# First full kernel for the DLRM tower: gathers, a three-layer compressed interaction network in 16 looped chunks, and the top MLP, with hand-written semaphores

A Trainium2 kernel in raw Bass, reviewed for correctness before it was run.

## The reference

~~~python
import numpy as np
import jax
import jax.numpy as jnp
def _softmax(x, axis=-1):
    return jax.nn.softmax(x, axis=axis)
def _gelu(x):
    return jax.nn.gelu(x, approximate=True)
def _silu(x):
    return jax.nn.silu(x)
def _sigmoid(x):
    return jax.nn.sigmoid(x)
def _layernorm(x, axis=-1, eps=1e-05):
    m = jnp.mean(x, axis=axis, keepdims=True)
    v = jnp.var(x, axis=axis, keepdims=True)
    return (x - m) / jnp.sqrt(v + eps)
def _scatter_add(tgt, idx, src, axis=0):
    return tgt.at[idx].add(src)
def _segment_sum(src, seg, n):
    return jax.ops.segment_sum(src, seg, n)
kernel_name = 'mk_dlrm_tower_d1_rec_r8_ad249d'
def setup_inputs(seed: int=0):
    np.random.seed(seed)
    _w = jnp.asarray
    def _rec_inputs():
        import jax
        import jax.numpy as jnp
        _tk = jax.random.key(seed)
        dense_ctx = jax.random.normal(jax.random.fold_in(_tk, 190), (512, 16), jnp.float32)
        ids = jnp.stack([jax.random.randint(jax.random.fold_in(_tk, 200 + f), (512,), 0, v, jnp.int32) for f, v in enumerate([1000, 1250, 1250, 1250, 12500, 12500, 125000, 1000, 1000, 12500, 125000, 1000, 1250, 12500, 1000, 12500, 1000, 12500, 12500, 1000, 125000, 1000, 12500, 125000, 1000, 125000, 12500, 125000, 125000, 1250, 125000, 1000, 1000, 1000, 12500, 12500, 125000, 125000, 12500])], axis=1)
        tbl_0 = 0.05 * jax.random.normal(jax.random.fold_in(_tk, 500 + 0), (1000, 16), jnp.float32)
        tbl_1 = 0.05 * jax.random.normal(jax.random.fold_in(_tk, 500 + 1), (1250, 16), jnp.float32)
        tbl_2 = 0.05 * jax.random.normal(jax.random.fold_in(_tk, 500 + 2), (1250, 16), jnp.float32)
        tbl_3 = 0.05 * jax.random.normal(jax.random.fold_in(_tk, 500 + 3), (1250, 16), jnp.float32)
        tbl_4 = 0.05 * jax.random.normal(jax.random.fold_in(_tk, 500 + 4), (12500, 16), jnp.float32)
        tbl_5 = 0.05 * jax.random.normal(jax.random.fold_in(_tk, 500 + 5), (12500, 16), jnp.float32)
        tbl_6 = 0.05 * jax.random.normal(jax.random.fold_in(_tk, 500 + 6), (125000, 16), jnp.float32)
        tbl_7 = 0.05 * jax.random.normal(jax.random.fold_in(_tk, 500 + 7), (1000, 16), jnp.float32)
        tbl_8 = 0.05 * jax.random.normal(jax.random.fold_in(_tk, 500 + 8), (1000, 16), jnp.float32)
        tbl_9 = 0.05 * jax.random.normal(jax.random.fold_in(_tk, 500 + 9), (12500, 16), jnp.float32)
        tbl_10 = 0.05 * jax.random.normal(jax.random.fold_in(_tk, 500 + 10), (125000, 16), jnp.float32)
        tbl_11 = 0.05 * jax.random.normal(jax.random.fold_in(_tk, 500 + 11), (1000, 16), jnp.float32)
        tbl_12 = 0.05 * jax.random.normal(jax.random.fold_in(_tk, 500 + 12), (1250, 16), jnp.float32)
        tbl_13 = 0.05 * jax.random.normal(jax.random.fold_in(_tk, 500 + 13), (12500, 16), jnp.float32)
        tbl_14 = 0.05 * jax.random.normal(jax.random.fold_in(_tk, 500 + 14), (1000, 16), jnp.float32)
        tbl_15 = 0.05 * jax.random.normal(jax.random.fold_in(_tk, 500 + 15), (12500, 16), jnp.float32)
        tbl_16 = 0.05 * jax.random.normal(jax.random.fold_in(_tk, 500 + 16), (1000, 16), jnp.float32)
        tbl_17 = 0.05 * jax.random.normal(jax.random.fold_in(_tk, 500 + 17), (12500, 16), jnp.float32)
        tbl_18 = 0.05 * jax.random.normal(jax.random.fold_in(_tk, 500 + 18), (12500, 16), jnp.float32)
        tbl_19 = 0.05 * jax.random.normal(jax.random.fold_in(_tk, 500 + 19), (1000, 16), jnp.float32)
        tbl_20 = 0.05 * jax.random.normal(jax.random.fold_in(_tk, 500 + 20), (125000, 16), jnp.float32)
        tbl_21 = 0.05 * jax.random.normal(jax.random.fold_in(_tk, 500 + 21), (1000, 16), jnp.float32)
        tbl_22 = 0.05 * jax.random.normal(jax.random.fold_in(_tk, 500 + 22), (12500, 16), jnp.float32)
        tbl_23 = 0.05 * jax.random.normal(jax.random.fold_in(_tk, 500 + 23), (125000, 16), jnp.float32)
        tbl_24 = 0.05 * jax.random.normal(jax.random.fold_in(_tk, 500 + 24), (1000, 16), jnp.float32)
        tbl_25 = 0.05 * jax.random.normal(jax.random.fold_in(_tk, 500 + 25), (125000, 16), jnp.float32)
        tbl_26 = 0.05 * jax.random.normal(jax.random.fold_in(_tk, 500 + 26), (12500, 16), jnp.float32)
        tbl_27 = 0.05 * jax.random.normal(jax.random.fold_in(_tk, 500 + 27), (125000, 16), jnp.float32)
        tbl_28 = 0.05 * jax.random.normal(jax.random.fold_in(_tk, 500 + 28), (125000, 16), jnp.float32)
        tbl_29 = 0.05 * jax.random.normal(jax.random.fold_in(_tk, 500 + 29), (1250, 16), jnp.float32)
        tbl_30 = 0.05 * jax.random.normal(jax.random.fold_in(_tk, 500 + 30), (125000, 16), jnp.float32)
        tbl_31 = 0.05 * jax.random.normal(jax.random.fold_in(_tk, 500 + 31), (1000, 16), jnp.float32)
        tbl_32 = 0.05 * jax.random.normal(jax.random.fold_in(_tk, 500 + 32), (1000, 16), jnp.float32)
        tbl_33 = 0.05 * jax.random.normal(jax.random.fold_in(_tk, 500 + 33), (1000, 16), jnp.float32)
        tbl_34 = 0.05 * jax.random.normal(jax.random.fold_in(_tk, 500 + 34), (12500, 16), jnp.float32)
        tbl_35 = 0.05 * jax.random.normal(jax.random.fold_in(_tk, 500 + 35), (12500, 16), jnp.float32)
        tbl_36 = 0.05 * jax.random.normal(jax.random.fold_in(_tk, 500 + 36), (125000, 16), jnp.float32)
        tbl_37 = 0.05 * jax.random.normal(jax.random.fold_in(_tk, 500 + 37), (125000, 16), jnp.float32)
        tbl_38 = 0.05 * jax.random.normal(jax.random.fold_in(_tk, 500 + 38), (12500, 16), jnp.float32)
        _rk = jax.random.fold_in(_tk, 7)
        W_top1 = 0.05 * jax.random.normal(jax.random.fold_in(_tk, 801), (400, 512), jnp.float32)
        W_top2 = 0.0441942 * jax.random.normal(jax.random.fold_in(_tk, 802), (512, 256), jnp.float32)
        W_top3 = 0.0625 * jax.random.normal(jax.random.fold_in(_tk, 803), (256, 1), jnp.float32)
        b_top1 = jnp.zeros((512,), jnp.float32)
        b_top2 = jnp.zeros((256,), jnp.float32)
        return (dense_ctx, ids, tbl_0, tbl_1, tbl_2, tbl_3, tbl_4, tbl_5, tbl_6, tbl_7, tbl_8, tbl_9, tbl_10, tbl_11, tbl_12, tbl_13, tbl_14, tbl_15, tbl_16, tbl_17, tbl_18, tbl_19, tbl_20, tbl_21, tbl_22, tbl_23, tbl_24, tbl_25, tbl_26, tbl_27, tbl_28, tbl_29, tbl_30, tbl_31, tbl_32, tbl_33, tbl_34, tbl_35, tbl_36, tbl_37, tbl_38, W_top1, b_top1, W_top2, b_top2, W_top3)
    dense_ctx, ids, tbl_0, tbl_1, tbl_2, tbl_3, tbl_4, tbl_5, tbl_6, tbl_7, tbl_8, tbl_9, tbl_10, tbl_11, tbl_12, tbl_13, tbl_14, tbl_15, tbl_16, tbl_17, tbl_18, tbl_19, tbl_20, tbl_21, tbl_22, tbl_23, tbl_24, tbl_25, tbl_26, tbl_27, tbl_28, tbl_29, tbl_30, tbl_31, tbl_32, tbl_33, tbl_34, tbl_35, tbl_36, tbl_37, tbl_38, W_top1, b_top1, W_top2, b_top2, W_top3 = _rec_inputs()
    def _L0_rec_setup():
        import jax, jax.numpy as jnp
        import numpy as np
        B, F0, D = (256, 39, 16)
        CROSS = [128, 128, 128]
        key = jax.random.key(seed)
        k0, k1, k2, k3 = jax.random.split(key, 4)
        inputs = jax.random.normal(k0, (B, F0, D), dtype=jnp.float32)
        f0 = jax.random.normal(k1, (F0 * F0, CROSS[0]), dtype=jnp.float32) * 0.05
        f1 = jax.random.normal(k2, (CROSS[0] * F0, CROSS[1]), dtype=jnp.float32) * 0.05
        f2 = jax.random.normal(k3, (CROSS[1] * F0, CROSS[2]), dtype=jnp.float32) * 0.05
        return {'inputs': inputs, 'f0': f0, 'f1': f1, 'f2': f2}
    _L0_rec_all = _L0_rec_setup()
    _L0_rec_in = {k: v for k, v in _L0_rec_all.items() if k in ('f0', 'f1', 'f2')}
    del _L0_rec_all
    return {'dense_ctx': dense_ctx, 'ids': ids, 'tbl_0': tbl_0, 'tbl_1': tbl_1, 'tbl_2': tbl_2, 'tbl_3': tbl_3, 'tbl_4': tbl_4, 'tbl_5': tbl_5, 'tbl_6': tbl_6, 'tbl_7': tbl_7, 'tbl_8': tbl_8, 'tbl_9': tbl_9, 'tbl_10': tbl_10, 'tbl_11': tbl_11, 'tbl_12': tbl_12, 'tbl_13': tbl_13, 'tbl_14': tbl_14, 'tbl_15': tbl_15, 'tbl_16': tbl_16, 'tbl_17': tbl_17, 'tbl_18': tbl_18, 'tbl_19': tbl_19, 'tbl_20': tbl_20, 'tbl_21': tbl_21, 'tbl_22': tbl_22, 'tbl_23': tbl_23, 'tbl_24': tbl_24, 'tbl_25': tbl_25, 'tbl_26': tbl_26, 'tbl_27': tbl_27, 'tbl_28': tbl_28, 'tbl_29': tbl_29, 'tbl_30': tbl_30, 'tbl_31': tbl_31, 'tbl_32': tbl_32, 'tbl_33': tbl_33, 'tbl_34': tbl_34, 'tbl_35': tbl_35, 'tbl_36': tbl_36, 'tbl_37': tbl_37, 'tbl_38': tbl_38, 'W_top1': W_top1, 'b_top1': b_top1, 'W_top2': W_top2, 'b_top2': b_top2, 'W_top3': W_top3, 'L0_rec_f0': _L0_rec_in['f0'], 'L0_rec_f1': _L0_rec_in['f1'], 'L0_rec_f2': _L0_rec_in['f2']}
def reference(dense_ctx, ids, tbl_0, tbl_1, tbl_2, tbl_3, tbl_4, tbl_5, tbl_6, tbl_7, tbl_8, tbl_9, tbl_10, tbl_11, tbl_12, tbl_13, tbl_14, tbl_15, tbl_16, tbl_17, tbl_18, tbl_19, tbl_20, tbl_21, tbl_22, tbl_23, tbl_24, tbl_25, tbl_26, tbl_27, tbl_28, tbl_29, tbl_30, tbl_31, tbl_32, tbl_33, tbl_34, tbl_35, tbl_36, tbl_37, tbl_38, W_top1, b_top1, W_top2, b_top2, W_top3, L0_rec_f0, L0_rec_f1, L0_rec_f2):
    import jax
    import jax.numpy as jnp
    def _L0_rec_ref(inputs, f0, f1, f2):
        import jax, jax.numpy as jnp
        import numpy as np
        B, F0, D = (256, 39, 16)
        CROSS = [128, 128, 128]
        filters = [f0, f1, f2]
        x0 = inputs
        xk = inputs
        outs = []
        for W in filters:
            b, f, d = x0.shape
            g = xk.shape[1]
            z = jnp.einsum('bfd,bgd->bfgd', x0, xk).reshape(b, f * g, d)
            cur = jnp.einsum('bpd,pm->bmd', z, W)
            outs.append(cur)
            xk = cur
        result = jnp.concatenate(outs, axis=1)
        return jnp.sum(result, axis=-1)
    e = jnp.stack([tbl_0[ids[:, 0]], tbl_1[ids[:, 1]], tbl_2[ids[:, 2]], tbl_3[ids[:, 3]], tbl_4[ids[:, 4]], tbl_5[ids[:, 5]], tbl_6[ids[:, 6]], tbl_7[ids[:, 7]], tbl_8[ids[:, 8]], tbl_9[ids[:, 9]], tbl_10[ids[:, 10]], tbl_11[ids[:, 11]], tbl_12[ids[:, 12]], tbl_13[ids[:, 13]], tbl_14[ids[:, 14]], tbl_15[ids[:, 15]], tbl_16[ids[:, 16]], tbl_17[ids[:, 17]], tbl_18[ids[:, 18]], tbl_19[ids[:, 19]], tbl_20[ids[:, 20]], tbl_21[ids[:, 21]], tbl_22[ids[:, 22]], tbl_23[ids[:, 23]], tbl_24[ids[:, 24]], tbl_25[ids[:, 25]], tbl_26[ids[:, 26]], tbl_27[ids[:, 27]], tbl_28[ids[:, 28]], tbl_29[ids[:, 29]], tbl_30[ids[:, 30]], tbl_31[ids[:, 31]], tbl_32[ids[:, 32]], tbl_33[ids[:, 33]], tbl_34[ids[:, 34]], tbl_35[ids[:, 35]], tbl_36[ids[:, 36]], tbl_37[ids[:, 37]], tbl_38[ids[:, 38]]], axis=1)
    z = _L0_rec_ref(e, L0_rec_f0, L0_rec_f1, L0_rec_f2)
    z = z.reshape(z.shape[0], -1)
    h = jnp.concatenate([z, dense_ctx], axis=1)
    h = jnp.maximum(h @ W_top1 + b_top1, 0.0)
    h = jnp.maximum(h @ W_top2 + b_top2, 0.0)
    y = h @ W_top3
    return y
_drawn_inputs = setup_inputs
def setup_inputs(seed=0):
    import zlib
    import numpy as np
    out = dict(_drawn_inputs(seed))
    spreads = {'b_top1': (0.0, 0.586), 'b_top2': (0.0, 0.1)}
    factors = {'tbl_0': 4.465,
     'tbl_1': 5.157,
     'tbl_2': 4.69,
     'tbl_3': 4.831,
     'tbl_4': 4.785,
     'tbl_5': 4.99,
     'tbl_6': 4.453,
     'tbl_7': 4.655,
     'tbl_8': 5.021,
     'tbl_9': 4.594,
     'tbl_10': 4.89,
     'tbl_11': 4.736,
     'tbl_12': 4.361,
     'tbl_13': 4.266,
     'tbl_14': 4.722,
     'tbl_15': 4.883,
     'tbl_16': 5.204,
     'tbl_17': 4.89,
     'tbl_18': 5.016,
     'tbl_19': 4.581,
     'tbl_20': 5.102,
     'tbl_21': 4.823,
     'tbl_22': 4.381,
     'tbl_23': 5.137,
     'tbl_24': 4.33,
     'tbl_25': 4.488,
     'tbl_26': 4.835,
     'tbl_27': 4.767,
     'tbl_28': 4.489,
     'tbl_29': 4.806,
     'tbl_30': 5.005,
     'tbl_31': 4.52,
     'tbl_32': 4.811,
     'tbl_33': 4.824,
     'tbl_34': 4.534,
     'tbl_35': 4.757,
     'tbl_36': 4.97,
     'tbl_37': 4.886,
     'tbl_38': 5.263,
     'L0_rec_f1': 5.247,
     'L0_rec_f2': 8.0}
    for name, (base, spread) in spreads.items():
        noise = np.random.default_rng([zlib.crc32(name.encode()), seed]).standard_normal(out[name].shape)
        drawn = base * np.exp(spread * noise) if base else spread * noise
        out[name] = jnp.asarray(drawn.astype(out[name].dtype))
    for name, factor in factors.items():
        out[name] = (out[name] * factor).astype(out[name].dtype)
    return out
~~~

## The kernel

A first version; none has passed the check yet.

The kernel gathers 39 embeddings per sample, splits each fp32 value into three bf16 parts, and transposes them so that selector matmuls can rebuild exact fp32 patterns in PSUM. Layer 0 uses the symmetry of the pair products (20 cyclic shifts instead of 39 × 39 pairs). Layer 1 multiplies field patterns by a copy of x1 spread through DRAM. Layer 2 is needed only summed over d, so it becomes a Gram matrix `g_sum` followed by 39 matmuls. The chunks are software-pipelined in `over_chunks`, and the top MLP reuses the SBUF and PSUM of the main loop.

~~~python
from contextlib import ExitStack
import concourse.bass as bass
import numpy as np
from concourse import mybir
F32 = mybir.dt.float32
BF16 = mybir.dt.bfloat16
I32 = mybir.dt.int32
ALU = mybir.AluOpType
ACT = mybir.ActivationFunctionType
AX_X = mybir.AxisListType.X
P = 128
BATCH = 512
FIELDS = 39
D = 16
MAPS = 128
PARTS = 3
PF = PARTS * FIELDS
GROUPS = BATCH // P
CB = 32
CHUNKS = BATCH // CB
PER_GROUP = P // CB
N = CB * D
SHIFTS = (FIELDS + 1) // 2
PER_TILE = 3
T0 = -(-SHIFTS // PER_TILE)
FI, GJ = 10, 4
FQ, GQ = P // 32, P // GJ
SB = 8
SUBS = CB // SB
FG = FIELDS + 1
H1, H2 = 512, 256
ITEMS0 = T0 + 2
ITEMS = T0 + 1 + FI
def tile_rows(t):
    return FIELDS * min(PER_TILE, SHIFTS - PER_TILE * t)
def build_program(nc, a):
    w1_rows = a["L0_rec_f1"].rearrange("(f q j) m -> f q (j m)", f=FIELDS, j=GJ)
    w2_rows = a["L0_rec_f2"].rearrange("(f g) m -> g f m", f=FIELDS)
    x1_dram = nc.dram_tensor("x1_dram", [CHUNKS, MAPS, N], F32, kind="Internal").ap()
    with ExitStack() as ctx:
        def sb(name, shape, dt=F32):
            return ctx.enter_context(nc.sbuf_tensor(name, shape, dt))
        def bank(name, shape, dt=F32):
            return ctx.enter_context(nc.psum_tensor(name, shape, dt))
        def sem(name):
            return ctx.enter_context(nc.semaphore(name))
        sel_field = sb("sel_field", [PF, FI, P], BF16)
        sel_shift = sb("sel_shift", [PF, T0 + 1, PER_TILE * FIELDS], BF16)
        sel_sum = sb("sel_sum", [PF, FIELDS], BF16)
        ident_b = sb("ident_b", [P, P], BF16)
        ident = sb("ident", [P, P])
        mask = sb("mask", [P, SB])
        w0 = sb("w0", [PER_TILE * FIELDS, T0, MAPS])
        w1 = sb("w1", [P, FI, GJ, MAPS])
        w2 = sb("w2", [P, FIELDS, MAPS])
        ids = sb("ids_sb", [P, GROUPS, FIELDS], I32)
        emb = sb("emb", [P, 2, FIELDS, D])
        emb_parts = sb("emb_parts", [P, D, PF], BF16)
        x0_parts = sb("x0_parts", [PF, CHUNKS * SUBS, D, SB], BF16)
        x0_thrice = sb("x0_thrice", [PER_TILE * FIELDS, N])
        z0 = sb("z0", [PER_TILE * FIELDS, 2, N])
        x1 = sb("x1", [MAPS, N])
        x1_pat = sb("x1_pat", [P, 2, GJ, N])
        z1 = sb("z1", [P, 2, GJ, N])
        x2 = sb("x2", [MAPS, SUBS, D * SB])
        x2_t = sb("x2_t", [P, SUBS, MAPS])
        x0_diag = sb("x0_diag", [P, SUBS, SB, FG])
        g_sum = sb("g_sum", [MAPS, FG, BATCH])
        out0 = sb("out0", [MAPS, BATCH])
        dense = sb("dense_sb", [P, GROUPS, D])
        dense_t = sb("dense_t", [D, BATCH])
        bias1 = sb("bias1", [P, H1 // P])
        bias2 = sb("bias2", [P, H2 // P])
        wt3 = sb("wt3", [P, H2 // P])
        wt1 = x1_pat[:, 0, 0:3, :]
        wt1_dense = x1_pat[0:D, 0, 3, :]
        wt2 = x1_pat[:, 1, 0:2, :].rearrange("p a (k n) -> p (a k) n", k=2)
        h1 = z1[:, 0, :, :]
        h2 = z1[:, 1, 0:2, :]
        out2 = z1[:, 1, 2, :]
        y = z1[0:1, 1, 3, :]
        w0_mirror = z1[0:PER_TILE * FIELDS, 1, 0:2, :].rearrange("p a (t m) -> p (a t) m", m=MAPS)[:, 0:T0, :]
        pat = bank("pat", [P, 2, N])
        acc1 = bank("acc1", [MAPS, N])
        acc0 = bank("acc0", [MAPS, N])
        x0t_ps = bank("x0t_ps", [P, N])
        x2t_ps = bank("x2t_ps", [P, SUBS, MAPS])
        wide = bank("wide", [P, 2, N])
        x0_t = x0t_ps[:, 0:SUBS * FIELDS].rearrange("p (s f) -> p s f", s=SUBS)
        h1_bank = [pat[:, 0, :], pat[:, 1, :], acc0[:], x0t_ps[:]]
        y_bank = x2t_ps[0:1, :, :].rearrange("o s m -> o (s m)")
        parts_t = wide[:, :, :].bitcast(BF16).rearrange("p a (d b) -> p (a d) b", b=P)
        consts_in = sem("consts_in")
        w0_in = sem("w0_in")
        w1_in = sem("w1_in")
        w2_in = sem("w2_in")
        dense_in = sem("dense_in")
        top_in = sem("top_in")
        small_in = sem("small_in")
        ids_in = sem("ids_in")
        gathered = [sem(f"gathered{n}") for n in range(2)]
        split_step = sem("split_step")
        parts_turned = sem("parts_turned")
        parts_kept = sem("parts_kept")
        w0_ready = sem("w0_ready")
        w1_pad = sem("w1_pad")
        mask_set = sem("mask_set")
        dense_turned = sem("dense_turned")
        dense_kept = sem("dense_kept")
        pat_ready = sem("pat_ready")
        thrice_ready = sem("thrice_ready")
        z0_ready = sem("z0_ready")
        l0_step = sem("l0_step")
        x1_ready = sem("x1_ready")
        x1_stored = sem("x1_stored")
        x1_pat_in = sem("x1_pat_in")
        out0_ready = sem("out0_ready")
        z1_ready = sem("z1_ready")
        l1_step = sem("l1_step")
        x2_ready = sem("x2_ready")
        x2_turned = sem("x2_turned")
        x2t_ready = sem("x2t_ready")
        x0t_ready = sem("x0t_ready")
        diag_ready = sem("diag_ready")
        g_ready = sem("g_ready")
        g_kept = sem("g_kept")
        out2_done = sem("out2_done")
        out2_ready = sem("out2_ready")
        h1_done = sem("h1_done")
        h1_ready = sem("h1_ready")
        h2_done = sem("h2_done")
        h2_ready = sem("h2_ready")
        y_done = sem("y_done")
        y_ready = sem("y_ready")
        y_out = sem("y_out")
        def at_least(eng, s, value):
            if not isinstance(value, int) or value > 0:
                eng.wait_ge(s, value)
        def is_first(c):
            return isinstance(c, int) and c == 0
        def over_chunks(eng, body, prepare):
            body(0, False, 1)
            with eng.Fori(0, GROUPS - 1) as t:
                prepare(t + 1)
                with eng.Fori(0, PER_GROUP) as q:
                    body(t * PER_GROUP + q + 1, False, t + 2)
            with eng.Fori(CHUNKS - PER_GROUP + 1, CHUNKS - 1) as c:
                body(c, False, GROUPS)
            body(CHUNKS - 1, True, GROUPS)
        def order(last):
            fields = [("field", i + 1) for i in range(FI - 1 if last else FI)]
            if last:
                return fields
            found = []
            for i, field in enumerate(fields):
                found.append(field)
                if i == 0:
                    found.append(("thrice", 0))
                found += [("shift", t) for t in range(2 * i, min(2 * i + 2, T0))]
            return found
        def pattern_ready(eng, c, last, what):
            n = order(last).index(what)
            at_least(eng, pat_ready, c * ITEMS + ITEMS0 + n + 1)
            return n % 2
        block = ctx.enter_context(nc.Block())
        @block.sync
        def _(sp):
            sp.dma_start(ids[:], a["ids"].rearrange("(t p) f -> p t f", p=P)).then_inc(ids_in, 16)
            for dst, name in ((ident_b, "ident_b"), (sel_shift, "sel_shift"), (sel_field, "sel_field"),
                              (sel_sum, "sel_sum"), (ident, "ident"), (mask, "mask")):
                sp.dma_start(dst[:], a[name]).then_inc(consts_in, 16)
            sp.dma_start(w0[:], a["w0_upper"]).then_inc(w0_in, 16)
            sp.dma_start(w0_mirror, a["w0_lower"]).then_inc(w0_in, 16)
            sp.dma_start(dense[:], a["dense_ctx"].rearrange("(t p) d -> p t d", p=P)).then_inc(dense_in, 16)
            for fq in range(FQ):
                fields = min(FI, FIELDS - FI * fq)
                sp.dma_start(w1[32 * fq:32 * fq + 32, 0:fields, :, :].rearrange("p f j m -> p f (j m)"),
                             w1_rows[FI * fq:FI * fq + fields, :, :].rearrange("f q n -> q f n")).then_inc(w1_in, 16)
            sp.dma_start(w2[:], w2_rows).then_inc(w2_in, 16)
            with nc.allow_non_contiguous_dma(reason="a few hundred words"):
                sp.dma_start(bias1[:], a["b_top1"].rearrange("(k p) -> p k", p=P)).then_inc(small_in, 16)
                sp.dma_start(bias2[:], a["b_top2"].rearrange("(k p) -> p k", p=P)).then_inc(small_in, 16)
                sp.dma_start(wt3[:], a["W_top3"].rearrange("(k p) o -> p (k o)", p=P)).then_inc(small_in, 16)
            def spread(c):
                at_least(sp, x1_ready, c + 1)
                sp.dma_start(x1_dram[c], x1[:]).then_inc(x1_stored, 16)
                at_least(sp, x1_stored, 16 * c + 16)
                if not (isinstance(c, int) and c < 2):
                    at_least(sp, z1_ready, FI * c - FI)
                for fq in range(FQ):
                    sp.dma_start(x1_pat[32 * fq:32 * fq + 32, c % 2, :, :].rearrange("q j n -> q (j n)"),
                                 x1_dram[c].rearrange("(q j) n -> q (j n)", j=GJ)).then_inc(x1_pat_in, 16)
            spread(0)
            spread(1)
            with sp.Fori(2, CHUNKS) as c:
                spread(c)
            sp.wait_ge(z1_ready, FI * CHUNKS)
            sp.dma_start(wt1, a["W_top1"][0:3 * MAPS, :].rearrange("(k p) n -> p k n", p=P)).then_inc(top_in, 16)
            sp.dma_start(wt1_dense, a["W_top1"][3 * MAPS:3 * MAPS + D, :]).then_inc(top_in, 16)
            sp.dma_start(wt2, a["W_top2"].rearrange("(k p) n -> p k n", p=P)).then_inc(top_in, 16)
            sp.wait_ge(y_ready, 1)
            sp.dma_start(a["out"].rearrange("b o -> o b"), y).then_inc(y_out, 16)
            sp.wait_ge(y_out, 16)
        def cut(eng, t):
            value = emb[:, t % 2, :, :].rearrange("p f d -> p d f")
            part = [emb_parts[:, :, FIELDS * k:FIELDS * k + FIELDS] for k in range(PARTS)]
            eng.wait_ge(gathered[t % 2], 16 * FIELDS * (t // 2 + 1))
            if t:
                eng.wait_ge(parts_turned, t)
            eng.tensor_copy(part[0], value).then_inc(split_step, 1)
            eng.wait_ge(split_step, 4 * t + 1)
            eng.tensor_tensor(value, value, part[0], ALU.subtract).then_inc(split_step, 1)
            eng.wait_ge(split_step, 4 * t + 2)
            eng.tensor_copy(part[1], value).then_inc(split_step, 1)
            eng.wait_ge(split_step, 4 * t + 3)
            eng.tensor_tensor(part[2], value, part[1], ALU.subtract).then_inc(split_step, 1)
        @block.gpsimd
        def _(pool):
            def gather(t):
                if t >= 2:
                    pool.wait_ge(split_step, 4 * (t - 1))
                for f in range(FIELDS):
                    pool.indirect_dma_start(
                        out=emb[:, t % 2, f, :], out_offset=None, in_=a[f"tbl_{f}"][:, :],
                        in_offset=bass.IndirectOffsetOnAxis(ap=ids[:, t, f:f + 1], axis=0),
                    ).then_inc(gathered[t % 2], 16)
            pool.wait_ge(ids_in, 16)
            gather(0)
            gather(1)
            for t in range(1, GROUPS):
                if t + 1 < GROUPS:
                    gather(t + 1)
                cut(pool, t)
        @block.vector
        def _(dve):
            dve.memset(w1[32 * (FQ - 1):P, FI - 1, :, :], 0.0).then_inc(w1_pad, 1)
            dve.wait_ge(consts_in, 96)
            dve.tensor_copy(x0_diag[:, :, :, FIELDS], mask[:].rearrange("p (o b) -> p o b", o=1)
                            .to_broadcast([P, SUBS, SB])).then_inc(mask_set, 1)
            dve.wait_ge(w0_in, 32)
            dve.tensor_tensor(w0[:], w0[:], w0_mirror, ALU.add).then_inc(w0_ready, 1)
            dve.wait_ge(dense_turned, 1)
            dve.tensor_copy(dense_t[:], x0t_ps[0:D, :]).then_inc(dense_kept, 1)
            cut(dve, 0)
            def products0(c, t, bank_of):
                rows = tile_rows(t)
                if t == 0:
                    at_least(dve, thrice_ready, c + 1)
                if not (isinstance(c, int) and c == 0 and t < 2):
                    at_least(dve, l0_step, c * T0 + max(t - 1, 0))
                dve.tensor_tensor(z0[0:rows, t % 2, :], pat[0:rows, bank_of, :], x0_thrice[0:rows, :],
                                  ALU.mult).then_inc(z0_ready, 1)
            def products1(c, i, bank_of):
                if i == 0:
                    at_least(dve, x1_pat_in, c * (16 * FQ) + 16 * FQ)
                if not (isinstance(c, int) and c == 0 and i < 2):
                    at_least(dve, l1_step, c * FI + (i - 1))
                dve.tensor_tensor(z1[:, i % 2, :, :], pat[:, bank_of:bank_of + 1, :].to_broadcast([P, GJ, N]),
                                  x1_pat[:, c % 2, :, :], ALU.mult).then_inc(z1_ready, 1)
            def sum_x1(c):
                at_least(dve, x1_ready, c + 1)
                dve.tensor_reduce(out0[:, bass.ds(c * CB, CB)].rearrange("m (s b) -> m s b", s=SUBS),
                                  x1[:].rearrange("m (s d b) -> m s b d", s=SUBS, d=D),
                                  AX_X, ALU.add).then_inc(out0_ready, 1)
            def diagonals(c):
                at_least(dve, x0t_ready, c + 1)
                at_least(dve, g_ready, c * SUBS)
                for s in range(SUBS):
                    dve.tensor_tensor(
                        x0_diag[:, s, :, 0:FIELDS], x0_t[:, s:s + 1, :].to_broadcast([P, SB, FIELDS]),
                        mask[:].rearrange("p (b o) -> p b o", o=1).to_broadcast([P, SB, FIELDS]),
                        ALU.mult).then_inc(diag_ready, 1)
            for t in range(T0):
                dve.wait_ge(pat_ready, t + 2)
                products0(0, t, t % 2)
            sum_x1(0)
            dve.wait_ge(pat_ready, ITEMS0)
            dve.wait_ge(w0_ready, 1)
            products1(0, 0, 1)
            def body(c, last, groups):
                for i in range(FI):
                    if i < FI - 1:
                        products1(c, i + 1, pattern_ready(dve, c, last, ("field", i + 1)))
                    elif not last:
                        products1(c + 1, 0, pattern_ready(dve, c, last, ("field", FI)))
                    if not last:
                        for t in range(2 * i, min(2 * i + 2, T0)):
                            products0(c + 1, t, pattern_ready(dve, c, last, ("shift", t)))
                    if i == 4 and not is_first(c):
                        diagonals(c - 1)
                    if i == 6 and not last:
                        sum_x1(c + 1)
            over_chunks(dve, body, lambda t: None)
            diagonals(CHUNKS - 1)
        @block.scalar
        def _(act):
            def keep_parts(t):
                at_least(act, parts_turned, t + 1)
                act.copy(x0_parts[:, bass.ds(t * (PER_GROUP * SUBS), PER_GROUP * SUBS), :, :],
                         parts_t[0:PF, :, :].rearrange("r d (s b) -> r s d b", b=SB)).then_inc(parts_kept, 1)
            def keep_thrice(c, bank_of):
                at_least(act, z0_ready, c * T0)
                act.copy(x0_thrice[:], pat[0:PER_TILE * FIELDS, bank_of, :]).then_inc(thrice_ready, 1)
            def keep_x1(c):
                at_least(act, l0_step, c * T0 + T0)
                at_least(act, x1_stored, c * 16)
                at_least(act, out0_ready, c)
                act.copy(x1[:], acc0[:]).then_inc(x1_ready, 1)
            def keep_x2(c):
                at_least(act, l1_step, c * FI + FI)
                at_least(act, x2_turned, c)
                act.copy(x2[:], acc1[:].rearrange("m (s n) -> m s n", s=SUBS)).then_inc(x2_ready, 1)
            def keep_x2_t(c):
                at_least(act, x2_turned, c + 1)
                at_least(act, g_ready, c * SUBS)
                act.copy(x2_t[:], x2t_ps[:]).then_inc(x2t_ready, 1)
            def keep_g(c):
                for s in range(SUBS):
                    at_least(act, g_ready, c * SUBS + s + 1)
                    act.copy(g_sum[:, :, bass.ds(c * CB + s * SB, SB)],
                             wide[:, s % 2, 0:SB * FG].rearrange("g (b f) -> g f b", b=SB)).then_inc(g_kept, 1)
            keep_parts(0)
            act.wait_ge(pat_ready, 1)
            keep_thrice(0, 1)
            keep_x1(0)
            def body(c, last, groups):
                if not is_first(c):
                    keep_x2(c - 1)
                if not last:
                    keep_thrice(c + 1, pattern_ready(act, c, last, ("thrice", 0)))
                    keep_x1(c + 1)
                if not is_first(c):
                    keep_x2_t(c - 1)
                    keep_g(c - 1)
            over_chunks(act, body, keep_parts)
            keep_x2(CHUNKS - 1)
            keep_x2_t(CHUNKS - 1)
            keep_g(CHUNKS - 1)
            act.wait_ge(out2_done, 1)
            act.copy(out2, acc1[:]).then_inc(out2_ready, 1)
            act.wait_ge(small_in, 48)
            for m in range(H1 // P):
                act.wait_ge(h1_done, m + 1)
                act.activation(h1[:, m, :], h1_bank[m], ACT.Relu, bias=bias1[:, m:m + 1]).then_inc(h1_ready, 1)
            for m in range(H2 // P):
                act.wait_ge(h2_done, m + 1)
                act.activation(h2[:, m, :], wide[:, m, :], ACT.Relu, bias=bias2[:, m:m + 1]).then_inc(h2_ready, 1)
            act.wait_ge(y_done, 1)
            act.copy(y, y_bank).then_inc(y_ready, 1)
        @block.tensor
        def _(pe):
            def turn_parts(t):
                at_least(pe, split_step, t * 4 + 4)
                at_least(pe, g_kept, (t - 1) * (PER_GROUP * SUBS) if not isinstance(t, int) else 0)
                for d in range(D):
                    last = pe.transpose(parts_t[0:PF, d, :], emb_parts[:, d, :], ident_b[:])
                last.then_inc(parts_turned, 1)
            def parts(c):
                return x0_parts[:, bass.ds(c * SUBS, SUBS), :, :].rearrange("r s d b -> r (s d b)")
            def pattern(sel, c, bank_of):
                pe.matmul(pat[0:sel.shape[1], bank_of, :], sel, parts(c), start=True, stop=True).then_inc(pat_ready, 1)
            def body_pattern(c, last, what):
                n = order(last).index(what)
                if n >= 2:
                    before, k = order(last)[n - 2]
                    if before == "field":
                        at_least(pe, z1_ready, c * FI + k + 1)
                    elif before == "thrice":
                        at_least(pe, thrice_ready, c + 2)
                    else:
                        at_least(pe, z0_ready, c * T0 + (T0 + k + 1))
                elif n == 1 or not is_first(c):
                    at_least(pe, z1_ready, c * FI + n)
                else:
                    pe.wait_ge(z0_ready, T0)
                kind, k = what
                if kind == "field":
                    pattern(sel_field[:, k % FI, :], c + 1 if k == FI else c, n % 2)
                elif kind == "thrice":
                    pattern(sel_shift[:, T0, :], c + 1, n % 2)
                else:
                    pattern(sel_shift[:, k, 0:tile_rows(k)], c + 1, n % 2)
            def layer0(c, t):
                at_least(pe, z0_ready, c * T0 + t + 1)
                if t == 0:
                    at_least(pe, x1_ready, c)
                rows = tile_rows(t)
                pe.matmul(acc0[:], w0[0:rows, t, :], z0[0:rows, t % 2, :],
                          start=(t == 0), stop=(t == T0 - 1)).then_inc(l0_step, 1)
            def layer1(c, i, j):
                if j == 0:
                    at_least(pe, z1_ready, c * FI + i + 1)
                    if i == 0:
                        at_least(pe, x2_ready, c)
                mm = pe.matmul(acc1[:], w1[:, i, j, :], z1[:, i % 2, j, :],
                               start=(i == 0 and j == 0), stop=(i == FI - 1 and j == GJ - 1))
                if j == GJ - 1:
                    mm.then_inc(l1_step, 1)
            def turn_x0(c):
                at_least(pe, diag_ready, c * SUBS)
                for s in range(SUBS):
                    last = pe.matmul(x0_t[:, s, :],
                                     x0_parts[:, bass.ds(c * SUBS + s, 1), :, :].rearrange("r o d b -> r (o d b)"),
                                     sel_sum[:], start=True, stop=True)
                last.then_inc(x0t_ready, 1)
            def turn_x2(c):
                at_least(pe, x2_ready, c + 1)
                at_least(pe, x2t_ready, c)
                for s in range(SUBS):
                    last = pe.transpose(x2t_ps[:, s, :], x2[:, s, :], ident[:])
                last.then_inc(x2_turned, 1)
            def sum_products(c, s):
                at_least(pe, diag_ready, c * SUBS + s + 1)
                if s == 0:
                    at_least(pe, x2t_ready, c + 1)
                at_least(pe, g_kept, c * SUBS + max(s - 1, 0))
                pe.matmul(wide[:, s % 2, 0:SB * FG], x2_t[:, s, :],
                          x0_diag[:, s, :, :].rearrange("p b f -> p (b f)"), start=True, stop=True).then_inc(g_ready, 1)
            pe.wait_ge(consts_in, 96)
            pe.wait_ge(dense_in, 16)
            for t in range(GROUPS):
                last = pe.transpose(x0t_ps[0:D, P * t:P * t + P], dense[:, t, :], ident[:])
            last.then_inc(dense_turned, 1)
            turn_parts(0)
            pe.wait_ge(parts_kept, 1)
            pattern(sel_shift[:, T0, :], 0, 1)
            pe.wait_ge(w0_ready, 1)
            for t in range(T0):
                if t == 1:
                    pe.wait_ge(thrice_ready, 1)
                elif t >= 2:
                    pe.wait_ge(z0_ready, t - 1)
                pattern(sel_shift[:, t, 0:tile_rows(t)], 0, t % 2)
                if t >= 1:
                    layer0(0, t - 1)
            layer0(0, T0 - 1)
            pe.wait_ge(z0_ready, T0 - 1)
            pattern(sel_field[:, 0, :], 0, 1)
            pe.wait_ge(w1_in, 16 * FQ)
            pe.wait_ge(w1_pad, 1)
            pe.wait_ge(dense_kept, 1)
            pe.wait_ge(mask_set, 1)
            def body(c, last, groups):
                if not is_first(c):
                    turn_x0(c - 1)
                body_pattern(c, last, ("field", 1))
                for i in range(FI):
                    layer1(c, i, 0)
                    if not last:
                        if i == 0:
                            at_least(pe, parts_kept, groups)
                            body_pattern(c, last, ("thrice", 0))
                        elif 2 * i - 1 < T0:
                            layer0(c + 1, 2 * i - 1)
                    if i == 4 and not is_first(c):
                        turn_x2(c - 1)
                    layer1(c, i, 1)
                    if i > 0 and 2 * i < T0 and not last:
                        body_pattern(c, last, ("shift", 2 * i))
                    if 5 <= i < 5 + SUBS and not is_first(c):
                        sum_products(c - 1, i - 5)
                    layer1(c, i, 2)
                    if not last:
                        if i == 0:
                            body_pattern(c, last, ("shift", 0))
                        elif 2 * i + 1 < T0:
                            body_pattern(c, last, ("shift", 2 * i + 1))
                    layer1(c, i, 3)
                    if i == 0 and not last:
                        body_pattern(c, last, ("shift", 1))
                    if i + 2 <= (FI - 1 if last else FI):
                        body_pattern(c, last, ("field", i + 2))
                    if 2 * i < T0 and not last:
                        layer0(c + 1, 2 * i)
            over_chunks(pe, body, turn_parts)
            turn_x0(CHUNKS - 1)
            turn_x2(CHUNKS - 1)
            for s in range(SUBS):
                sum_products(CHUNKS - 1, s)
            pe.wait_ge(w2_in, 16)
            pe.wait_ge(g_kept, CHUNKS * SUBS)
            for f in range(FIELDS):
                last = pe.matmul(acc1[:], w2[:, f, :], g_sum[:, f, :], start=(f == 0), stop=(f == FIELDS - 1))
            last.then_inc(out2_done, 1)
            pe.wait_ge(top_in, 48)
            pe.wait_ge(out0_ready, CHUNKS)
            for m in range(H1 // P):
                cols = slice(P * m, P * m + P)
                pe.matmul(h1_bank[m], wt1_dense[:, cols], dense_t[:], start=True, stop=False)
                pe.matmul(h1_bank[m], wt1[:, 0, cols], out0[:], start=False, stop=False)
                pe.matmul(h1_bank[m], wt1[:, 1, cols], g_sum[:, FIELDS, :], start=False, stop=False)
            pe.wait_ge(out2_ready, 1)
            for m in range(H1 // P):
                pe.matmul(h1_bank[m], wt1[:, 2, P * m:P * m + P], out2, start=False, stop=True).then_inc(h1_done, 1)
            for k in range(H1 // P):
                pe.wait_ge(h1_ready, k + 1)
                for m in range(H2 // P):
                    mm = pe.matmul(wide[:, m, :], wt2[:, k, P * m:P * m + P], h1[:, k, :],
                                   start=(k == 0), stop=(k == H1 // P - 1))
                    if k == H1 // P - 1:
                        mm.then_inc(h2_done, 1)
            pe.wait_ge(small_in, 48)
            for k in range(H2 // P):
                pe.wait_ge(h2_ready, k + 1)
                last = pe.matmul(y_bank, wt3[:, k:k + 1], h2[:, k, :], start=(k == 0), stop=(k == H2 // P - 1))
            last.then_inc(y_done, 1)
def selectors():
    field = np.zeros((PARTS, FIELDS, FI, P), np.float32)
    for i in range(FI):
        for row in range(P):
            f = FI * (row // GQ) + i
            if f < FIELDS:
                field[:, f, i, row] = 1
    shift = np.zeros((PARTS, FIELDS, T0 + 1, PER_TILE, FIELDS), np.float32)
    for g in range(FIELDS):
        for u in range(PER_TILE):
            shift[:, g, T0, u, g] = 1
            for t in range(T0):
                shift[:, (g + PER_TILE * t + u) % FIELDS, t, u, g] = 1
    total = np.zeros((PARTS, FIELDS, FIELDS), np.float32)
    total[:, np.arange(FIELDS), np.arange(FIELDS)] = 1
    return (field.reshape(PF, FI, P), shift.reshape(PF, T0 + 1, PER_TILE * FIELDS), total.reshape(PF, FIELDS))
def shift_rows():
    upper = np.full((PER_TILE * FIELDS, T0), -1)
    lower = np.full((PER_TILE * FIELDS, T0), -1)
    for s in range(SHIFTS):
        for g in range(FIELDS):
            row, t, h = FIELDS * (s % PER_TILE) + g, s // PER_TILE, (g + s) % FIELDS
            upper[row, t] = g * FIELDS + h
            if s:
                lower[row, t] = h * FIELDS + g
    return upper, lower
def kernel(**inputs):
    import concourse.bacc as bacc
    import ml_dtypes
    from concourse.bass_utils import run_bass_kernel_spmd
    arrays = {name: np.ascontiguousarray(value) for name, value in inputs.items()}
    bf16 = np.dtype(ml_dtypes.bfloat16)
    field, shift, total = selectors()
    arrays["sel_field"], arrays["sel_shift"], arrays["sel_sum"] = field.astype(bf16), shift.astype(bf16), total.astype(bf16)
    arrays["ident"] = np.eye(P, dtype=np.float32)
    arrays["ident_b"] = np.eye(P, dtype=np.float32).astype(bf16)
    arrays["mask"] = np.tile(np.eye(SB, dtype=np.float32), (P // SB, 1))
    w0_rows = arrays.pop("L0_rec_f0")
    for name, rows in zip(("w0_upper", "w0_lower"), shift_rows()):
        laid = np.zeros((*rows.shape, MAPS), w0_rows.dtype)
        laid[rows >= 0] = w0_rows[rows[rows >= 0]]
        arrays[name] = laid
    nc = bacc.Bacc("TRN2", target_bir_lowering=False, num_devices=1)
    a = {name: nc.dram_tensor(f"in_{name}", value.shape, mybir.dt.from_np(value.dtype), kind="ExternalInput").ap()
         for name, value in arrays.items()}
    a["out"] = nc.dram_tensor("out_y", (BATCH, 1), F32, kind="ExternalOutput").ap()
    build_program(nc, a)
    result = run_bass_kernel_spmd(nc, [{f"in_{name}": value for name, value in arrays.items()}], core_ids=[0])
    return result.results[0]["out_y"]
~~~

## The check

The check is the build for the chip, then a run in the instruction-level simulator with its race detector on. The run must end, and the outputs must be finite and agree with the reference within bounds. The ways it can end:

A. it passes
B. a data race: two accesses to the same memory (SBUF, PSUM or DRAM) that nothing orders, a PSUM bank conflict among them
C. a semaphore race: a wait that different increments can meet, or an increment or clear that is not ordered with a wait and can change what the wait sees
D. deadlock or hang: instructions wait on each other for ever, whether the build finds the cycle, the simulator stops, or the run times out
E. NaN or inf turns up in an output or on the way
F. wrong values: finite, but they differ from the reference by more than the check allows
G. a read of memory that was never written or still holds another tile's data, or an access out of bounds
H. the build refuses the kernel: no space, an operand or instruction that the hardware rules do not allow, or a check of the builder such as low-precision accumulation
I. the chip stops the program with an error

## The review, before the run

**Pattern banks.** `order(False)` has 18 entries, equal to `ITEMS`. PE issues F1, thrice, S0, S1, F2, S2, S3, F3, S4, S5, F4, S6, F5 to F10, which is the same order. The length is even, so bank parity repeats in each chunk.
- For n ≥ 2, PE waits for the consumer of item n−2.
- For n = 0 it waits `z1_ready` ≥ 10c (F9 of the chunk before), and for n = 1 ≥ 10c+1 (F10).
- Chunk 0 starts after `z0_ready` 7. The last body has nine fields, and its parity also holds.

**z0 and z1.** z0 has two buffers and seven tiles. Tiles 0 and 1 wait `l0_step` ≥ 7c and tile t waits 7c+t−1, so the odd count does no harm. z1 waits `l1_step` ≥ 10c+i−1, which is right across chunks. `w0_mirror` lies in z1, and `dve.wait_ge(w0_ready, 1)` precedes the first product.

**x1.** `keep_x1(c)` waits for the store (`c * 16`) and for the sum (`out0_ready`). The loads into `x1_pat` follow `x1_stored` and `z1_ready` ≥ 10(c−1), the last read of chunk c−2. The four loads share `x1_pat_in`. Loads of chunk c+1 need x1_ready ≥ c+2, hence products0(c+1), which DVE issues after its wait for 64(c+1). Increments of two chunks therefore cannot mix.

**wide.** It serves `parts_t`, the Gram products and h2.
- turn_parts(t) waits `g_kept` ≥ 16(t−1), exactly the products issued by body 4(t−1).
- `sum_products` comes after `at_least(pe, parts_kept, groups)`.
- Alternate banks wait `c * SUBS + max(s - 1, 0)`.
- h2 waits for 64.

**Other banks.** acc0 waits `x1_ready`, acc1 waits `x2_ready`, x2t_ps waits `x2t_ready`, and x0t_ps waits `dense_kept` and then `diag_ready`. In the tail, `z1_ready` 160, `out0_ready` 16, `diag_ready` 64 and `x2t_ready` 16 cover every bank reused.

**Gathers.** gather(t) waits for cut(t−2), and each cut waits for all 39 × 16 increments. DVE makes the first four `split_step` increments. Pool begins its own only after `parts_turned` ≥ 1, so the two sources are ordered. Each step of a cut waits for the one before.

**Hangs.** In body c the chain is keep_x2(c−1), thrice, seven layer-0 tiles, keep_x1(c+1), turn_x2, keep_x2_t, sum_products. Each link needs only PE items issued earlier. DVE's `diagonals(c - 1)` at i = 4 needs turn_x0, issued at the head of the body. sum_x1(c+1) at i = 6 needs layer-0 tile 6, issued at i = 3. The loops cover c = 0, 1–12, 13–14 and 15. Totals agree: z1 1+150+9 = 160, out0 16, g 64, parts 4.

**Layouts and values.** 39 is odd, so shifts 1–19 meet each pair once and `w0_upper` plus `w0_lower` is right. Tile 6 has 78 rows on both sides. Columns are (s d b) throughout, and x0_diag with its mask column yields the Gram sums and the sum of x2. The missing 40th field has zero selectors and a zeroed w1 block. Three bf16 parts keep fp32 accuracy.

**Uninitialised bytes.** The w1 pad, the mask column, all 512 columns of dense_t and all 128 pattern rows are written before use. Several starts in one bank only clear bits, and none of those groups accumulates later. The Trainium skill's page "PSUM — Partial Sum Buffer" says that data survive this.

**Space.** PSUM takes 2+1+1+1+1+2 = 8 banks. SBUF, rounded to 32 bytes per tensor, comes to about 211,680 bytes per partition. The Trainium skill's page "SBUF — State Buffer" leaves about 208 KiB, or 212,992. It fits with some 1.3 KB over.

**Least trust.** The build deserves the least: that thin SBUF margin, and the many register expressions in waits and addresses, such as `x1_pat[:, c % 2, :, :]` and `FI * c - FI`. No line contradicts them, but nothing shown proves them either. Among the orderings, `wide` has three owners, and its waits close.

Chances: A 0.70, B 0.06, C 0.04, D 0.04, E 0.01, F 0.03, G 0.02, H 0.09, I 0.01.

Forecast: A

## The result

The version passed the check.

## Why

The version passed. No earlier try and no run with a part left out is shown, so the reasons below come from reading the lines, and each slip named is "not run".

**The two `pat` banks.** `order(False)` has 18 entries, which equals `ITEMS`, so `n % 2` continues evenly from one body to the next. Before item n ≥ 2, PE waits for the consumer of `order(last)[n - 2]`, the last reader of that bank. After chunk 0, whose item 0 waits `z0_ready` at T0 instead, items 0 and 1 wait `at_least(pe, z1_ready, c * FI + n)`: 10c is the product of the last body's ninth field, and 10c+1 that of its tenth. With 17 items the last would sit in bank 0, and item 0, waiting only for 10c, could overwrite it unread.

**`wide`, with three owners.**
- Group transposes follow Gram copies through `at_least(pe, g_kept, (t - 1) * (PER_GROUP * SUBS) if not isinstance(t, int) else 0)`. `turn_parts(t)` runs just before body 4(t−1)+1, when chunks up to 4(t−1)−1 have been summed. Four products each make exactly 16(t−1).
- Gram products follow the copy of the transposes through `at_least(pe, parts_kept, groups)`, at i = 0 and before the first product at i = 5.
- Within a chunk, `c * SUBS + max(s - 1, 0)` waits for the copy of s−2, which had the same bank.

Without the first wait, the transposes of groups 2 and 3 could write while ScalarE still copied s = 2 or 3, since the last product had waited only for the copy of s = 1.

**`x1` and its copy through DRAM.** `keep_x1(c)` waits for the store, `at_least(act, x1_stored, c * 16)`, and for the sum, `at_least(act, out0_ready, c)`. The loads wait for the store and then for `FI * c - FI`, which is all products through chunk c−2, the last user of that half of `x1_pat`. By the lines this last wait is already implied: `x1_ready` at c+1 needs layer-0 tile 6 of chunk c, which PE issues in body c−1 after its own wait for 10(c−1)+4 products.

**Shared semaphores.** `x1_pat_in` takes four loads per chunk and is read at 64(c+1). The loads of chunk c+1 need `x1_ready` at c+2, hence the layer-0 products of chunk c+1. VectorE issues those after its wait for 64(c+1), so increments of two chunks cannot mix. `split_step` is raised first by VectorE and then by GpSimd. `eng.wait_ge(parts_turned, t)` keeps GpSimd back until PE has seen the first four increments and turned that group.

**No cycle.** In body c, PE issues the last layer-0 tile at i = 3, `turn_x2` at i = 4 and the first Gram product at i = 5. ScalarE runs `keep_x1(c + 1)` before `keep_x2_t(c - 1)`, and the tile it needs comes earlier in PE's stream than the product that needs `x2_t`. VectorE's `diagonals(c - 1)` needs `turn_x0`, at the head of the body, and through `g_ready` the Gram products of chunk c−2, issued in the body before.

**Values.** Shifts 0 to 19 over 39 fields meet every unordered pair once, and the two halves of the filter are added into `w0`. The absent fortieth field has zero selectors and a zeroed block of `w1`.

**Space.** The listed tensors fill eight PSUM banks. SBUF comes to about 211,680 bytes against about 212,992 usable, and the build accepted it.

**Not settled.** The pass does not show how far the values lay from the bounds, nor which waits are spare.

## On a chip

The pass gives no run time and no result from silicon. The Trainium skill's page "PSUM — Partial Sum Buffer" says 2-byte transposes write slots in pairs as aligned words; the rows of 128 elements in `parts_t` keep that rule, so no fault is expected there. Nothing shown tells how the simulator models it, nor how close the chip's fp32 matmuls and activations come to the simulator's.

## The review in hindsight

The forecast was right. What decided it was counting rather than trusting the names of the semaphores: 18 items against `ITEMS`, "exactly the products issued by body 4(t−1)" for `wide`, and the totals 1+150+9 for `z1_ready`. Most of the reused buffers it discusses were closed by a quoted wait or a worked count; for the reuse of `acc0`, `acc1`, `x2t_ps` and `x0t_ps` before the tail it gives only the names of semaphores, and it does not discuss the reuse of `x2`, `x2_t`, `x0_thrice`, `x0_diag` and some others.

The hang section followed one body across PE, ScalarE and VectorE in issue order. That is the form of argument needed when all three wait on each other in the same trip.

The review put its least trust in the build, because of the 1.3 KB left in SBUF and the register expressions. The build accepted both. The byte count stands when each tensor is summed again from its shape.

One small gap: "Three bf16 parts keep fp32 accuracy" is stated without its reason. Each subtraction in `cut` leaves the residue that the next part rounds, and three bf16 significands together cover an fp32 one. The claim was sound, and the pass agrees with it, though the pass shows only that the values lie within the bounds.

## What to carry to other kernels

When two PSUM banks alternate by item number inside a loop, check that the number of items per trip is even, and work out by number which reader the first items of the next trip must wait for. When one bank has several owners, check each handover in both directions, since a wait that orders A before B says nothing of B before A. When several DMAs share a semaphore, find the line that keeps the next batch from starting before this one has fully landed or the wait on it has passed; the DMA page shows that otherwise early completions can fill the count.
